# A change to a kernel

A Trainium2 kernel in raw Bass. Each change is traced through the code before it is run; then its result is given, and at the end why.

## The inputs

From the reference program:

~~~python
kernel_name = 'mk_seq_postln_d2_jaxref_r8_00c114'
~~~

The reference program's inputs, by name, type and shape:

~~~text
L0_attn_x: float32 [2, 1024, 256]
L0_attn_in_proj_w: float32 [1160, 256]
L0_attn_conv_w: float32 [640, 4]
L0_attn_conv_b: float32 [640]
L0_attn_dt_bias: float32 [8]
L0_attn_A_log: float32 [8]
L0_attn_D: float32 [8]
L0_attn_norm_w: float32 [512]
L0_attn_out_proj_w: float32 [256, 512]
L0_ffn_w1: float32 [704, 256]
L0_ffn_w2: float32 [704, 256]
L0_ffn_w3: float32 [256, 704]
L1_attn_W_qkv: float32 [256, 8192]
L1_attn_W_z: float32 [256, 4096]
L1_attn_W_b: float32 [256, 32]
L1_attn_W_a: float32 [256, 32]
L1_attn_conv_weight: float32 [8192, 4]
L1_attn_dt_bias: float32 [32]
L1_attn_A_log: float32 [32]
L1_attn_norm_w: float32 [128]
L1_attn_W_out: float32 [4096, 256]
L1_ffn_gate_w: float32 [704, 256]
L1_ffn_up_w: float32 [704, 256]
L1_ffn_down_w: float32 [256, 704]
L1_ffn_gate_s: float32 [704]
L1_ffn_up_s: float32 [704]
L1_ffn_down_s: float32 [256]
~~~

## The kernel

This version passes the check below. Parts that the changes do not touch are left out, as marked.

~~~python
from contextlib import ExitStack, contextmanager
import numpy as np
import concourse.bass as bass
from concourse import mybir
F32 = mybir.dt.float32
BF16 = mybir.dt.bfloat16
F32R = mybir.dt.float32r
I32 = mybir.dt.int32
ALU = mybir.AluOpType
ACT = mybir.ActivationFunctionType
AX = mybir.AxisListType.X
P = 128
B, L, D = 2, 1024, 256
KT = D // P
N = B * L
W = 512
C = 128
NC = L // C
# ... lines 19 to 21 left out
DI, DS, MH, HD = 512, 64, 8, 64
# ... lines 23 to 25 left out
HK, HV = 16, 32
HEADS = HK
R = HV // HK
U = NC * R
# ... lines 30 to 91 left out
def layernorm(nc, k, banks, r, x, part):
    G = r.shape[2] // W
    with ExitStack() as ctx:
# ... lines 95 to 99 left out
        with stage(nc, "mean_ready", "centred", "squared", "var_ready", "std_ready", "inv_ready",
# ... lines 101 to 122 left out
            def _(act):
                for g in range(G):
# ... lines 125 to 131 left out
                    act.activation(std[:, g % 2, :], banks[2 + g % 2][:, :], ACT.Sqrt,
                                   bias=k.eps5[:, :]).then_inc(std_ready, 1)
# ... lines 134 to 151 left out
def ffn(nc, k, banks, x, r, part, w_up, w_gate, w_down, ternary, scales=None):
    G = N // W
    with ExitStack() as ctx:
# ... lines 155 to 192 left out
        if ternary:
            size = sb("ffn_size", [P, 3])
            half = sb("ffn_half", [P, 2, 3])
# ... lines 196 to 333 left out
def projected_conv(nc, pairs, raw, steps, plain=()):
    S, T = len(steps), len(steps) + len(plain)
    with stage(nc, "product", "evacuated", "tapped", "ready", "chained") as (
# ... lines 337 to 349 left out
        def _(act):
# ... lines 351 to 354 left out
            for s, (w, cols, taps, bias, out) in enumerate(steps):
# ... lines 356 to 363 left out
                else:
                    act.activation(out, src, ACT.Identity, scale=taps[:, TAPS - 1:TAPS],
                                   bias=bias).then_inc(evacuated, 1)
# ... lines 367 to 376 left out
        def _(dve):
            n = 0
            for s, (w, cols, taps, bias, out) in enumerate(steps):
                m = w.shape[2]
                dve.wait_ge(evacuated, s + 1)
                for j in range(TAPS - 1):
                    if j:
                        dve.wait_ge(chained, n)
                    ins = dve.scalar_tensor_tensor(out=out, in0=raw[0:m, s % 2, j:j + L],
# ... lines 386 to 393 left out
def mamba_scalars(nc, k, banks, t, x):
    both = lambda ap: ap.rearrange("p (c b h) -> p c b h", b=B, h=MH)
    bias = t.per_head[:, 0, :].unsqueeze(1).unsqueeze(1).to_broadcast([P, NC, B, MH])
# ... lines 397 to 588 left out
def mamba(nc, k, banks, pairs, x, r, a):
    with ExitStack() as ctx:
        sb = lambda n, s: ctx.enter_context(nc.sbuf_tensor(n, s, F32))
        w = sb("m_w", [P, KT, MIN])
        wo = sb("m_wo", [P, DI // P, D])
# ... lines 594 to 601 left out
        S = sb("m_S", [DS, B, DI])
# ... lines 603 to 676 left out
S32 = 32
NB32 = C // S32
units = lambda m: m.rearrange("p c r l -> p (c r) l")
# ... lines 680 to 682 left out
def delta_scalars(nc, k, banks, t, a, x, b):
# ... lines 684 to 686 left out
    with stage(nc, "projected", "moved", "softened", "log_ready", "sums_ready", "rows_ready", "beta_exp",
# ... lines 688 to 706 left out
        def _(dve):
# ... lines 708 to 719 left out
            dve.tensor_scalar(t.beta[:, :, :], t.beta[:, :, :], 1.0, None, ALU.add).then_inc(step, 1)
# ... lines 721 to 726 left out
            for m in range(2):
                ins = dve.tensor_copy(t.rows[:, 0, m, :], banks[4 + m][:, 0:C])
            ins.then_inc(rows_moved, 1)
# ... lines 730 to 732 left out
        def _(act):
            act.wait_ge(moved, 1)
            act.activation(t.beta[:, :, :], t.beta[:, :, :], ACT.Exp, scale=-1.0).then_inc(beta_exp, 1)
            act.activation(t.u[:, 1, :, :], t.u[:, 0, :, :], ACT.Abs).then_inc(softened, 1)
            act.wait_ge(softened, 1)
            act.activation(t.u[:, 1, :, :], t.u[:, 1, :, :], ACT.Exp, scale=-1.0).then_inc(softened, 1)
            act.wait_ge(softened, 2)
            act.activation(t.u[:, 1, :, :], t.u[:, 1, :, :], ACT.Ln, bias=k.ones[:, 0:1]).then_inc(softened, 1)
            act.wait_ge(step, 4)
            for j, f in enumerate((NUPTO, AFTER, ALL)):
                act.activation(field(f), by_head(banks[1 + j][:, 0:NC * HV].rearrange("p (c h) -> p c h", h=HV)),
                               ACT.Exp).then_inc(softened, 1)
            act.wait_ge(rows_moved, 1)
            for m in range(2):
                ins = act.activation(t.rows[:, 1, m, :], banks[4 + m][:, 0:C], ACT.Exp)
            ins.then_inc(rows_moved, 1)
        @block.sync
        def _(sp):
            sp.wait_ge(rows_moved, 2)
            for f in range(2):
                for m in range(2):
                    sp.dma_start(a.rows[f, b, 4 * m:4 * m + 4, :, :].rearrange("c h l -> (c h) l"),
                                 t.rows[:, f, m, :]).then_inc(rows_stored, 16)
            sp.wait_ge(rows_stored, 64)
SEMAPHORES = (
    "keys_seen", "rest_ready", "news", "decayed", "news_moved", "state_add", "state_ready", "outs", "gated",
# ... lines 759 to 765 stand in the diff
class Step:
    def __init__(self, before, b, h, scan=False, follow=False, conv=False, past=False, load_wo=False, load_w=False):
        self.before, self.b, self.h, self.o = before, b, h, 1 - b
        self.hn = h if b == 0 else (h + 1 if h is not None else None)
        self.hc = h + 1 if h is not None else None
        self.scan, self.follow, self.conv, self.past = scan, follow, conv, past
        self.load_wo, self.load_w = load_wo, load_w
        names = []
        for c in range(NC):
            if scan:
# ... lines 776 to 778 left out
                    names.append(f"z{c + 1}")
            names += {0: ["nk", "nq"] if follow else [],
                      1: ["vt0", "vt1"] if follow else [],
                      2: (["vt2", "vt3"] if follow else []) + (["pyt0", "pyt1"] if past else []),
# ... lines 783 to 790 stand in the diff
        self.first = 1 if past else 0
        self.first_guess = 1 if follow or past else 0
        self.z = before.after if before else dict.fromkeys(SEMAPHORES, 0)
        here = dict.fromkeys(SEMAPHORES, 0)
        if scan:
            here.update(keys_seen=NC - 1, rest_ready=NC - 1, news=NC, decayed=NC - 1, news_moved=NC,
                        state_add=NC - 1, state_ready=NC - 1, outs=NC, gated=NC)
# ... lines 798 to 804 stand in the diff
        halves = int(past) + int(scan)
        sets = int(scan) + int(follow or past)
        here.update(y_squared=halves, y_summed=halves, var_ready=halves, y_normed=halves, guessed=sets,
                    newton=12 * sets, wo_in=16 if load_wo else 0, w_in=32 if load_w else 0)
        self.after = {n: self.z[n] + here[n] for n in SEMAPHORES}
def steps(nc, k, banks, t, a, x, *todo):
# ... lines 811 to 813 left out
    pair = lambda bank: bank[:, 0:R * P]
    flat = lambda m: m.rearrange("p r l -> p (r l)")
    wide = k.psum[:, 0:2, :].rearrange("p j l -> p (j l)")
    key, qe, V, K, PT, TT, mine, sc = ((lambda m: (lambda p: m[:, p]))(m) for m in (
        t.key, t.qe, t.V, t.K, t.PT, t.TT, t.mine, t.sc))
# ... lines 819 to 821 left out
    def since(eng, sem, n):
        if n > 0:
            eng.wait_ge(sem, n)
    with stage(nc, "spare_ready", "free6", "free7", *SEMAPHORES) as (
            block, spare_ready, free6, free7,
            keys_seen, rest_ready, news, decayed, news_moved, state_add, state_ready, outs, gated,
# ... lines 828 to 834 stand in the diff
        def _(sp):
            for it in plan:
                b, h, o, hn, hc, at, z, before = it.b, it.h, it.o, it.hn, it.hc, it.at, it.z, it.before
                scan, follow, conv, past = it.scan, it.follow, it.conv, it.past
                first, first_guess, load_wo, load_w = it.first, it.first_guess, it.load_wo, it.load_w
                spare = lambda n: banks[6 + at[n] % 2]
                given = lambda n: free[at[n] % 2]
                moved = lambda eng, n: eng.wait_ge(given(n), at[n] // 2 + 1)
                if follow:
                    since(sp, outs, z["outs"])
                    sp.dma_start(qe(o).rearrange("p c r l -> p c (r l)"),
                                 a.rows[1, o, :, bass.ds(R * hn, R), :].rearrange("c r l -> c (r l)").partition_broadcast(P)
                                 ).then_inc(decay_in, 16)
                    sp.dma_start(t.inv[:, :], a.seed).then_inc(seed_in, 16)
                    for q in range(NB32):
                        rows = slice(q * S32, (q + 1) * S32)
                        if q == 0:
                            sp.wait_ge(E_ready, z["E_ready"] + NC)
                        sp.dma_start(a.blocks[q].rearrange("u j i -> j u i"),
                                     units(t.E[:, :, :, :])[rows, :, rows]).then_inc(blocks_out, 16)
                    sp.wait_ge(blocks_out, z["blocks_out"] + 16 * NB32)
                    sp.wait_ge(spare_ready, at["nq"] + 1)
# ... lines 857 to 859 left out
                if load_wo:
                    if past:
                        sp.wait_ge(spare_ready, at["po1"] + 1)
                    sp.dma_start(t.wo[:, :, :], row(a.w_out, h).rearrange("o p k f -> p (o k) f")).then_inc(wo_in, 16)
                if conv:
                    if follow:
                        sp.wait_ge(PT_ready, z["PT_ready"] + 2)
# ... lines 867 to 869 left out
                if follow:
                    sp.wait_ge(solve_step, z["solve_step"] + STEPS)
                    for e in range(2):
                        sp.dma_start(a.solved.rearrange("q u (t e) i -> e (q u) t i", e=2)[e],
                                     t.inv[64 * e:64 * e + 64, :].rearrange("p (t i) -> p t i", i=S32)).then_inc(back_out, 16)
                    sp.wait_ge(back_out, z["back_out"] + 32)
                    for q in range(NB32):
                        rows = slice(q * S32, (q + 1) * S32)
                        sp.dma_start(t.TTc[rows, :, :], a.solved[q].rearrange("u k i -> k u i")).then_inc(back_in, 16)
                    for q in range(NB32):
                        rows = slice(q * S32, (q + 1) * S32)
# ... lines 881 to 896 left out
        def _(pool):
            for it in plan:
                b, h, o, hn, hc, at, z, before = it.b, it.h, it.o, it.hn, it.hc, it.at, it.z, it.before
                scan, follow, conv, past = it.scan, it.follow, it.conv, it.past
                first, first_guess, load_wo, load_w = it.first, it.first_guess, it.load_wo, it.load_w
                spare = lambda n: banks[6 + at[n] % 2]
                given = lambda n: free[at[n] % 2]
                moved = lambda eng, n: eng.wait_ge(given(n), at[n] // 2 + 1)
# ... lines 905 to 939 left out
                if follow:
# ... lines 941 to 943 left out
                    for r in range(R):
                        ins = pool.tensor_tensor(qe(o)[:, :, r, :], qe(o)[:, :, r, :], q, ALU.mult)
# ... lines 946 to 972 left out
        def _(pe):
            count = 0
            for it in plan:
                b, h, o, hn, hc, at, z, before = it.b, it.h, it.o, it.hn, it.hc, it.at, it.z, it.before
                scan, follow, conv, past = it.scan, it.follow, it.conv, it.past
                first, first_guess, load_wo, load_w = it.first, it.first_guess, it.load_wo, it.load_w
                spare = lambda n: banks[6 + at[n] % 2]
                given = lambda n: free[at[n] % 2]
                moved = lambda eng, n: eng.wait_ge(given(n), at[n] // 2 + 1)
                def take(name):
                    nonlocal count
                    assert at[name] == count, (name, names, count)
                    if count >= 2:
                        pe.wait_ge(free[count % 2], count // 2)
                    count += 1
                    return spare(name)
# ... lines 989 to 997 left out
                def gate(c):
# ... lines 999 to 1002 left out
                    mm.then_inc(spare_ready, 1)
# ... lines 1004 to 1011 left out
                def turn(name, parts):
# ... lines 1013 to 1015 left out
                    mm.then_inc(spare_ready, 1)
                def turn_y(name, half, i):
                    turn(name, [t.y[:, half, 2 * i + c, r * P:(r + 1) * P] for r in range(R) for c in range(2)])
                def project(name, i):
                    out = take(name)
                    for r in range(R):
                        mm = pe.matmul(out[:, :], t.wo[:, r, i * P:(i + 1) * P], t.yT[:, r, :], start=r == 0, stop=r == R - 1)
                    mm.then_inc(spare_ready, 1)
                for c in range(NC):
                    p = c % 2
                    if c == 0:
                        since(pe, w_in, z["w_in"])
                    if scan and c == 0:
                        gate(0)
                    if conv and c == 0:
                        piece(0, 0)
                        piece(0, 1)
                    if scan and c:
                        pe.wait_ge(state_ready, z["state_ready"] + c)
# ... lines 1035 to 1040 stand in the diff
                    if follow and c == 2:
                        pe.wait_ge(E_ready, z["E_ready"] + NC)
                        pe.wait_ge(silu_done, z["silu_done"] + 2)
                        gram(0, t.cq[:, :])
                    if follow and c == 3:
                        pe.wait_ge(PT_ready, z["PT_ready"] + 1)
                        gram(1, t.cq[:, :])
# ... lines 1048 to 1056 stand in the diff
                            pe.wait_ge(rest_ready, z["rest_ready"] + c)
                        rest = V(b)[:, 0, :] if c == 0 else t.rest[:, :]
                        for r in range(R):
                            mm = pe.matmul(banks[3][:, r * P:(r + 1) * P], TT(b)[:, c * R + r, :], rest[:, r * P:(r + 1) * P],
                                           start=True, stop=True)
                        mm.then_inc(news, 1)
                        if c:
                            pe.wait_ge(gated, z["gated"] + c)
# ... lines 1065 to 1070 stand in the diff
                        gram(0, key(o))
                    if conv and c and c % 2 == 0:
                        piece(c // 2, 2)
                        piece(c // 2, 3)
                    if scan and c < NC - 1:
                        pe.wait_ge(decayed, z["decayed"] + c + 1)
                        pe.matmul(pair(banks[2]), K(b)[:, c, :], t.Und[:, p, :], start=True, stop=True).then_inc(state_add, 1)
                    if scan:
                        if c == 0:
                            since(pe, gated, z["gated"])
                        pe.wait_ge(news_moved, z["news_moved"] + c + 1)
# ... lines 1082 to 1089 left out
                    if follow and c == 0:
                        out = take("nk")
                        pe.wait_ge(squared, z["squared"] + 1)
                        norm(out, t.E[:, 0:4, :, :].rearrange("p c r l -> p (c r l)")).then_inc(spare_ready, 1)
                    if conv and c == 0:
                        piece(0, 3)
                    if follow and c == 0:
                        out = take("nq")
                        pe.wait_ge(squared, z["squared"] + 2)
                        norm(out, t.blk[:, :]).then_inc(spare_ready, 1)
# ... lines 1100 to 1107 left out
                    if past and c == 3:
                        moved(pe, "pyt0")
                        moved(pe, "pyt1")
                        for i in range(KT):
                            project(f"po{i}", i)
                    if follow and c == 4:
                        for i in range(2):
                            turn(f"kt{i}", [cut(key(o), 4 * i + j) for j in range(4)])
                    if scan and c == 6:
                        pe.wait_ge(y_normed, z["y_normed"] + first + 1)
                        for i in range(2):
                            turn_y(f"yt{i}", 0, i)
# ... lines 1120 to 1166 stand in the diff
                b, h, o, hn, hc, at, z, before = it.b, it.h, it.o, it.hn, it.hc, it.at, it.z, it.before
                scan, follow, conv, past = it.scan, it.follow, it.conv, it.past
                first, first_guess, load_wo, load_w = it.first, it.first_guess, it.load_wo, it.load_w
                spare = lambda n: banks[6 + at[n] % 2]
                given = lambda n: free[at[n] % 2]
                moved = lambda eng, n: eng.wait_ge(given(n), at[n] // 2 + 1)
                def silu(i, dst, src):
                    act.activation(dst, src, ACT.Silu).then_inc(silu_done, 1)
                def square_y(n, half):
                    act.activation(t.yq[:, :], t.y[:, half, :, :].rearrange("p c u -> p (c u)"), ACT.Square).then_inc(y_squared, 1)
                def move_yT(name, i):
                    act.wait_ge(spare_ready, at[name] + 1)
                    act.activation(t.yT[:, :, 2 * i * C:2 * (i + 1) * C], spare(name).rearrange("p (r l) -> p r l", r=R),
                                   ACT.Copy, scale=t.nw[:, 0:1]).then_inc(given(name), 1)
                def gate(c):
                    act.wait_ge(spare_ready, at[f"z{c}"] + 1)
                    since(act, gated, z["gated"] + c - 1)
                    act.activation(t.z[:, c % 2, :], pair(spare(f"z{c}")), ACT.Silu).then_inc(given(f"z{c}"), 1)
                for c in range(NC):
                    p = c % 2
                    if follow and c == 0:
                        since(act, keys_seen, z["keys_seen"])
                        since(act, tapped, z["tapped"] - 3)
                        silu(0, key(o), t.ck[:, :])
                    if scan:
                        act.wait_ge(news, z["news"] + c + 1)
                        since(act, outs, z["outs"] + c - 1)
                    if scan and c < NC - 1:
                        for r in range(R):
                            ins = act.activation(t.Und[:, p, r * P:(r + 1) * P], banks[3][:, r * P:(r + 1) * P], ACT.Copy,
                                                 scale=sc(b)[:, 2, c, r:r + 1])
                        ins.then_inc(decayed, 1)
                    if scan:
# ... lines 1200 to 1205 stand in the diff
                    if scan and c == 0:
                        gate(0)
                    if follow and c == 0:
                        since(act, tapped, z["tapped"])
                        silu(1, t.cq[:, :], t.cq[:, :])
                        act.wait_ge(silu_done, z["silu_done"] + 2)
                        act.activation(t.blk[:, :], t.cq[:, :], ACT.Square).then_inc(squared, 1)
                    if past and c == 0:
                        since(act, gated, z["gated"])
                        square_y(0, 1)
                    if scan and c < NC - 1:
# ... lines 1217 to 1220 left out
                    if conv and c % 2 == 0:
# ... lines 1222 to 1225 left out
                        if follow:
                            if s == 1:
                                act.wait_ge(spare_ready, at["vt3"] + 1)
# ... lines 1229 to 1237 left out
                    if follow and c == 4:
                        for i in range(2):
                            act.wait_ge(spare_ready, at[f"kt{i}"] + 1)
                            act.activation(K(o)[:, 4 * i:4 * i + 4, :].rearrange("p c a -> p (c a)"), spare(f"kt{i}")[:, :],
                                           ACT.Copy).then_inc(given(f"kt{i}"), 1)
                    if scan and c == 4:
                        act.wait_ge(gated, z["gated"] + 4)
                        if past:
                            act.wait_ge(spare_ready, at["po1"] + 1)
                        square_y(first, 0)
                    if scan and c == 6:
                        act.wait_ge(y_summed, z["y_summed"] + first + 1)
                        for i in range(2):
# ... lines 1251 to 1276 stand in the diff
                b, h, o, hn, hc, at, z, before = it.b, it.h, it.o, it.hn, it.hc, it.at, it.z, it.before
                scan, follow, conv, past = it.scan, it.follow, it.conv, it.past
                first, first_guess, load_wo, load_w = it.first, it.first_guess, it.load_wo, it.load_w
                spare = lambda n: banks[6 + at[n] % 2]
                given = lambda n: free[at[n] % 2]
                moved = lambda eng, n: eng.wait_ge(given(n), at[n] // 2 + 1)
                def tap(s, j):
# ... lines 1284 to 1288 left out
                    dve.scalar_tensor_tensor(out=out[:, j:], in0=wide[:, 0:L - j], scalar=t.taps[:, s, TAPS - 1 - j:TAPS - j],
                                             in1=out[:, j:], op0=ALU.mult, op1=ALU.add).then_inc(
                                                 tapped if j == TAPS - 1 else chained, 1)
                def weigh(half, f, out, ready):
                    dve.wait_ge(grams, z["grams"] + (1 if f else 3) + half)
                    for c in range(4 * half, 4 * half + 4):
                        for r in range(R):
                            ins = dve.scalar_tensor_tensor(out=out[:, c, r, :], in0=cut(banks[5], c % 4),
                                                           scalar=t.sc[:, o, f, c, r:r + 1], in1=t.G[:, c, r, :],
                                                           op0=ALU.mult, op1=ALU.mult)
                        if f:
                            ins.then_inc(ready, 1)
                    if not f:
                        ins.then_inc(ready, 1)
                def guess(out, m):
                    return dve.tensor_scalar(out.bitcast(I32), m.bitcast(I32), -0.5, MAGIC, ALU.mult, ALU.add)
                def rms(n, var):
                    dve.wait_ge(y_squared, z["y_squared"] + n)
                    dve.tensor_reduce(t.ss[:, :], t.yq[:, :].rearrange("p (g u) -> p g u", u=P), AX, ALU.add).then_inc(y_summed, 1)
                    dve.wait_ge(y_summed, z["y_summed"] + n)
                    dve.tensor_scalar(var, t.ss[:, :], 1.0 / P, 1e-6, ALU.mult, ALU.add).then_inc(var_ready, 1)
                def move_v(m):
                    dve.wait_ge(spare_ready, at[f"vt{m}"] + 1)
                    for i in range(2):
                        c = 2 * m + i
                        ins = dve.tensor_scalar(V(o)[:, c, :], spare(f"vt{m}")[:, i * R * P:(i + 1) * R * P],
                                                t.root[:, c:c + 1], None, ALU.mult)
                    ins.then_inc(given(f"vt{m}"), 1)
                def add(name, i, at_col):
                    dve.wait_ge(spare_ready, at[name] + 1)
                    cols = t.acc[:, i, at_col:at_col + W]
                    dve.tensor_tensor(cols, cols, spare(name)[:, :], ALU.add).then_inc(given(name), 1)
                for c in range(NC):
                    p = c % 2
                    if scan and c:
                        dve.wait_ge(keys_seen, z["keys_seen"] + c)
                        dve.wait_ge(news, z["news"] + c)
                        for r in range(R):
                            ins = dve.scalar_tensor_tensor(out=t.rest[:, r * P:(r + 1) * P], in0=banks[2][:, r * P:(r + 1) * P],
# ... lines 1328 to 1333 stand in the diff
                        weigh(0, 0, PT(o), PT_ready)
                    if conv and c % 2:
                        tap(c // 2, 1)
                    if scan:
# ... lines 1338 to 1341 left out
                        elif c < NC - 1:
                            for r in range(R):
                                ins = dve.scalar_tensor_tensor(out=t.S[:, r, :], in0=t.S[:, r, :],
                                                               scalar=t.mine[:, b, ALL, c, r:r + 1],
                                                               in1=banks[2][:, r * P:(r + 1) * P], op0=ALU.mult, op1=ALU.add)
                            ins.then_inc(state_ready, 1)
                        dve.wait_ge(outs, z["outs"] + c + 1)
                        moved(dve, f"z{c}")
                        if past and c == 4:
                            dve.wait_ge(spare_ready, at["pyt1"] + 1)
# ... lines 1352 to 1356 left out
                    if follow and c == 0:
                        dve.wait_ge(spare_ready, at["nk"] + 1)
                        dve.wait_ge(mine_ready, z["mine_ready"] + 1)
                        dve.tensor_scalar(t.sums[:, 0, :], spare("nk")[:, 0:NC], 1e-6, None, ALU.add).then_inc(given("nk"), 1)
# ... lines 1361 to 1373 left out
                    if follow and c == 0:
                        dve.wait_ge(spare_ready, at["nq"] + 1)
                        dve.tensor_scalar(t.sums[:, 1, :], spare("nq")[:, 0:NC], 1e-6, float(P), ALU.add, ALU.mult
                                          ).then_inc(given("nq"), 1)
# ... lines 1378 to 1380 left out
                    if (follow or past) and c == 0:
                        guess(t.roots[:, :, :], t.sums[:, :, :]).then_inc(guessed, 1)
# ... lines 1383 to 1385 left out
                    if follow and c == 1:
                        dve.wait_ge(roots, z["roots"] + 1)
                        move_v(0)
                        move_v(1)
                    if follow and c == 3:
                        weigh(1, 0, PT(o), PT_ready)
                    if past and c == 3:
                        for i in range(KT):
                            add(f"po{i}", i, o * L + W)
                    if scan and c == 5:
                        rms(first + 1, t.var[:, :])
                        dve.wait_ge(var_ready, z["var_ready"] + first + 1)
                        guess(t.rstd[:, :], t.var[:, :]).then_inc(guessed, 1)
                    if follow and c == 6:
                        dve.wait_ge(back_in, z["back_in"] + 16 * 2 * NB32)
                        for q, at_col in ((0, 0), (1, S32), (2, 0)):
# ... lines 1402 to 1425 stand in the diff
        sb = lambda n, s: ctx.enter_context(nc.sbuf_tensor("d_" + n, s, F32))
        t.acc = sb("acc", [P, KT, N])
        t.tab = sb("tab", [P, B, HK, FIELDS, NC, R])
        t.taps_all = sb("taps_all", [P, HK, 4, TAPS])
        t.nw = sb("nw", [P, 1])
        t.w, t.wz, t.wo = sb("w", [P, KT, 4 * P]), sb("wz", [P, KT, R * P]), sb("wo", [P, R, D])
        t.far = sb("far", [P, P])
        with ExitStack() as early:
# ... lines 1434 to 1437 left out
            t.rows = sb2("rows", [P, 2, 2, C])
            t.eye = sb2("eye", [P, 2, S32 // 2, S32])
            with stage(nc, "loaded", "decayed", "zeroed", "eye_drawn", "eye_stored") as (
                    block, loaded, decayed, zeroed, eye_drawn, eye_stored):
                @block.sync
                def _(sp):
# ... lines 1444 to 1449 left out
                    for e in range(2):
                        half = slice(64 * e, 64 * e + 64)
                        sp.dma_start(a.seed[half], t.eye[half, e, :, :].rearrange("p t i -> p (t i)")).then_inc(eye_stored, 16)
# ... lines 1453 to 1455 left out
                def _(act):
                    act.wait_ge(loaded, 80)
                    act.activation(t.nega[:, :], t.heads[:, 1, :], ACT.Exp).then_inc(decayed, 1)
# ... lines 1459 to 1477 left out
        t.taps, t.ngc = sb("taps", [P, 4, TAPS]), sb("ngc", [P, NC, R])
        t.mine, t.sc = sb("mine", [P, B, FIELDS, NC, R]), sb("sc", [P, B, 3, NC, R])
        t.ik, t.root, t.iq = sb("ik", [P, NC]), sb("root", [P, NC]), sb("iq", [P, B, NC])
        t.sums, t.roots, t.spare = (sb(n, [P, 3, NC]) for n in ("sums", "roots", "spare"))
# ... lines 1482 to 1485 left out
        t.V, t.TT = sb("V", [P, B, NC, R * P]), sb("TT", [P, B, U, C])
        t.G, t.E = sb("G", [P, NC, R, C]), sb("E", [P, NC, R, C])
        t.Tc, t.TTc = sb("Tc", [P, U, 64]), sb("TTc", [P, U, S32])
        t.blk, t.inv, t.prod = sb("blk", [P, S32 * S32]), sb("inv", [P, S32 * S32 // 2]), sb("prod", [P, S32 * S32 // 2])
        t.X64, t.X32 = t.blk[:, :].rearrange("p (u i) -> p u i", i=64), t.prod[:, :].rearrange("p (u i) -> p u i", i=S32)
        t.y, t.yq = sb("y", [P, 2, NC // 2, R * P]), sb("yq", [P, NC // 2 * R * P])
        t.yT = t.yq[:, :].rearrange("p (r l) -> p r l", r=R)
        t.z, t.rest = sb("z", [P, 2, R * P]), sb("rest", [P, R * P])
        t.Un, t.Und, t.S = sb("Un", [P, 2, R * P]), sb("Und", [P, 2, R * P]), sb("S", [P, R, P])
# ... lines 1495 to 1517 left out
        k.upto, k.after, k.later_block = sb("upto", [P, P]), sb("after", [P, P]), sb("later_block", [P, P])
# ... lines 1519 to 1524 left out
        banks = [k.psum[:, i, :] for i in range(8)]
# ... lines 1526 to 1552 left out
def layout(i):
    t = lambda m: np.ascontiguousarray(np.asarray(m).T)
    g = {n: np.asarray(v) for n, v in i.items()}
    rows = lambda *v: np.ascontiguousarray(np.broadcast_to(np.stack(v), (P, len(v), len(v[0]))))
# ... lines 1557 to 1583 left out
def build(nc, arrays, parts="mfdg"):
# ... lines 1585 to 1594 left out
    a.rows = nc.dram_tensor("rows", (2, B, NC, HV, C), F32, kind="Internal").ap()
# ... lines 1596 to 1608 left out
~~~

## The check

Each version is built for the chip and then run in the instruction-level simulator with its race detector on. The run must end, and the outputs must be finite and agree with the reference within bounds. A version can fail by a data race, a semaphore race, a deadlock, NaN or inf, wrong values, a read of memory that it has not written, or a refusal by the build. The simulator fills memory that was never written with NaN and refuses most reads of bytes that still belong to an earlier tile.

## Change 1, to the kernel above

~~~diff
--- before.py
+++ after.py
@@ -759,7 +759,7 @@
     "silu_done", "squared", "scales", "grams", "E_ready", "PT_ready",
     "mine_ready", "taps_ready", "ngc_ready", "rows_in", "decay_in", "qe_ready", "masked", "G_ready",
     "product", "started", "chained", "tapped", "blocks_out", "blocks_in", "seed_in", "solve_step",
-    "back_out", "back_in", "turned", "y_moved",
+    "back_out", "back_in", "turned", "joined", "x_moved", "y_moved", "t_moved",
     "y_squared", "y_summed", "var_ready", "guessed", "roots", "newton", "y_normed", "wo_in", "w_in")
 STEPS = 2 * (S32 - 1)
 BODY = 3
@@ -783,8 +783,7 @@
                       3: ["po0", "po1"] if past else [],
                       4: ["kt0", "kt1"] if follow else [],
                       6: (["yt0", "yt1"] if scan else []) + (["x32"] if follow else []),
-                      7: (["y32"] if follow else []) + (["o0", "o1"] if scan else [])
-                      + (["x64a", "x64b", "t64a", "t64b"] if follow else [])}.get(c, [])
+                      7: (["y32"] if follow else []) + (["o0", "o1"] if scan else [])}.get(c, [])
         base = before.uses if before else 0
         self.at = {n: base + i for i, n in enumerate(names)}
         self.uses = base + len(names)
@@ -798,7 +797,7 @@
         if follow:
             here.update(silu_done=4, squared=2, scales=2, grams=4, E_ready=NC, PT_ready=2,
                         mine_ready=1, decay_in=16, qe_ready=1, blocks_out=16 * NB32, blocks_in=32, seed_in=16,
-                        solve_step=STEPS, back_out=32, back_in=32 * NB32, turned=1, y_moved=1, roots=1)
+                        solve_step=STEPS, back_out=32, back_in=32 * NB32, turned=1, joined=4, x_moved=3, y_moved=1, t_moved=3, roots=1)
         if conv:
             here.update(taps_ready=1, ngc_ready=1, rows_in=16, masked=2, G_ready=2, product=4, started=4,
                         chained=8, tapped=4)
@@ -828,7 +827,7 @@
             silu_done, squared, scales, grams, E_ready, PT_ready,
             mine_ready, taps_ready, ngc_ready, rows_in, decay_in, qe_ready, masked, G_ready,
             product, started, chained, tapped, blocks_out, blocks_in, seed_in, solve_step,
-            back_out, back_in, turned, y_moved,
+            back_out, back_in, turned, joined, x_moved, y_moved, t_moved,
             y_squared, y_summed, var_ready, guessed, roots, newton, y_normed, wo_in, w_in):
         free = (free6, free7)
         @block.sync
@@ -1035,6 +1034,16 @@
                         if c > 1:
                             pe.wait_ge(rest_ready, z["rest_ready"] + c - 1)
                         pe.matmul(pair(banks[2]), cut(key(b), c), flat(t.S[:, :, :]), start=True, stop=True).then_inc(keys_seen, 1)
+                    if follow and c == 7:
+                        out = take("y32")
+                        pe.wait_ge(x_moved, z["x_moved"] + 1)
+                        moved(pe, "x32")
+                        for u in range(U):
+                            to = slice(u * S32, (u + 1) * S32)
+                            pe.matmul(banks[5][32:64, to], t.TTc[32:64, u, :], t.X32[32:64, u, :], start=True, stop=True)
+                            pe.matmul(out[64:96, to], t.X32[96:128, u, :], t.TTc[96:128, u, :], start=True, stop=True)
+                            mm = pe.matmul(banks[5][0:32, to], t.X32[32:64, u, :], t.TTc[32:64, u, :], start=True, stop=True)
+                        mm.then_inc(spare_ready, 1)
                     if follow and c == 1:
                         pe.wait_ge(E_ready, z["E_ready"] + NC // 2)
                         gram(1, key(o))
@@ -1048,9 +1057,8 @@
                     if conv and c and c % 2 == 0:
                         piece(c // 2, 0)
                         piece(c // 2, 1)
-                    if scan and c == 0:
-                        since(pe, free6, (it.before.uses + 1) // 2 if before else 0)
-                        since(pe, free7, it.before.uses // 2 if before else 0)
+                    if c == 0:
+                        since(pe, t_moved, z["t_moved"])
                     if scan:
                         since(pe, news_moved, z["news_moved"] + c)
                         if c:
@@ -1065,6 +1073,11 @@
                             for r in range(R):
                                 pe.matmul(banks[4][:, r * P:(r + 1) * P], qe(b)[:, c, r, :], t.S[:, r, :],
                                           start=r == 0, stop=False)
+                    if scan and c == 7:
+                        moved(pe, "yt0")
+                        moved(pe, "yt1")
+                        since(pe, wo_in, z["wo_in"] + (16 if load_wo else 0))
+                        project("o0", 0)
                     if follow and c == 0:
                         since(pe, PT_ready, z["PT_ready"])
                         pe.wait_ge(silu_done, z["silu_done"] + 1)
@@ -1120,47 +1133,47 @@
                     if follow and c == 6:
                         out = take("x32")
                         pe.wait_ge(turned, z["turned"] + 1)
-                        for g in (0, 2):
-                            lo, hi = slice(g * S32, (g + 1) * S32), slice((g + 1) * S32, (g + 2) * S32)
-                            for u in range(U):
-                                mm = pe.matmul(out[hi, u * S32:(u + 1) * S32], units(t.E[:, :, :, :])[lo, u, hi],
-                                               t.Tc[lo, u, 0:S32], start=True, stop=True)
+                        since(pe, PT_ready, z["PT_ready"] + 2)
+                        for u in range(U):
+                            to = slice(u * S32, (u + 1) * S32)
+                            pe.matmul(banks[5][32:64, to], units(t.E[:, :, :, :])[0:32, u, 32:64], t.Tc[0:32, u, 0:S32],
+                                      start=True, stop=True)
+                            mm = pe.matmul(out[96:128, to], units(t.E[:, :, :, :])[64:96, u, 96:128], t.Tc[64:96, u, 0:S32],
+                                           start=True, stop=True)
                         mm.then_inc(spare_ready, 1)
                     if follow and c == 7:
-                        out = take("y32")
-                        moved(pe, "x32")
-                        for g in (0, 2):
-                            lo, hi = slice(g * S32, (g + 1) * S32), slice((g + 1) * S32, (g + 2) * S32)
-                            for u in range(U):
-                                if g == 0:
-                                    pe.matmul(out[hi, u * S32:(u + 1) * S32], t.TTc[hi, u, :], t.X32[hi, u, :],
-                                              start=True, stop=True)
-                                mm = pe.matmul(out[lo, u * S32:(u + 1) * S32], t.X32[hi, u, :], t.TTc[hi, u, :],
-                                               start=True, stop=True)
-                        mm.then_inc(spare_ready, 1)
+                        lo, hi = slice(0, 64), slice(64, 128)
+                        def x64(bank, u):
+                            return pe.matmul(bank[hi, u % 8 * 64:(u % 8 + 1) * 64], units(t.E[:, :, :, :])[lo, u, hi],
+                                             t.Tc[lo, u, :], start=True, stop=True)
+                        def t64(bank, u):
+                            return pe.matmul(bank[lo, u % 8 * 64:(u % 8 + 1) * 64], t.X64[hi, u, :], TT(o)[hi, u, hi],
+                                             start=True, stop=True)
+                        pe.wait_ge(y_moved, z["y_moved"] + 1)
+                        pe.wait_ge(t_moved, z["t_moved"] + 1)
+                        for u in range(8):
+                            mm = x64(banks[5], u)
+                        mm.then_inc(joined, 1)
                     if scan and c == 7:
-                        moved(pe, "yt0")
-                        moved(pe, "yt1")
-                        since(pe, wo_in, z["wo_in"] + (16 if load_wo else 0))
-                        for i in range(KT):
-                            project(f"o{i}", i)
+                        out = take("o1")
+                        pe.matmul(out[:, :], t.wo[:, 0, P:2 * P], t.yT[:, 0, :], start=True, stop=False)
                     if follow and c == 7:
-                        lo, hi = slice(0, 64), slice(64, 128)
-                        pe.wait_ge(y_moved, z["y_moved"] + 1)
-                        for i, name in enumerate(("x64a", "x64b")):
-                            out = take(name)
-                            for u in range(8):
-                                mm = pe.matmul(out[hi, u * 64:(u + 1) * 64], units(t.E[:, :, :, :])[lo, 8 * i + u, hi],
-                                               t.Tc[lo, 8 * i + u, :], start=True, stop=True)
-                            mm.then_inc(spare_ready, 1)
-                        moved(pe, "y32")
-                        for i, name in enumerate(("t64a", "t64b")):
-                            out = take(name)
-                            moved(pe, ("x64a", "x64b")[i])
-                            for u in range(8):
-                                mm = pe.matmul(out[lo, u * 64:(u + 1) * 64], t.X64[hi, 8 * i + u, :],
-                                               TT(o)[hi, 8 * i + u, hi], start=True, stop=True)
-                            mm.then_inc(spare_ready, 1)
+                        pe.wait_ge(x_moved, z["x_moved"] + 2)
+                        if scan:
+                            pe.wait_ge(news_moved, z["news_moved"] + NC)
+                        for u in range(8):
+                            mx = x64(banks[3], 8 + u)
+                            if u == 7:
+                                mx.then_inc(joined, 1)
+                            mt = t64(banks[5], u)
+                        mt.then_inc(joined, 1)
+                    if scan and c == 7:
+                        pe.matmul(out[:, :], t.wo[:, 1, P:2 * P], t.yT[:, 1, :], start=False, stop=True).then_inc(spare_ready, 1)
+                    if follow and c == 7:
+                        pe.wait_ge(x_moved, z["x_moved"] + 3)
+                        for u in range(8):
+                            mm = t64(banks[3], 8 + u)
+                        mm.then_inc(joined, 1)
         @block.scalar
         def _(act):
             for it in plan:
@@ -1200,6 +1213,7 @@
                         act.activation(t.Un[:, p, :], pair(banks[3]), ACT.Copy).then_inc(news_moved, 1)
                     if c == 0:
                         since(act, spare_ready, before.uses if before else 0)
+                        since(act, joined, z["joined"])
                     if follow and c == 0:
                         act.wait_ge(silu_done, z["silu_done"] + 1)
                         act.activation(t.E[:, 0:4, :, :].rearrange("p c r l -> p (c r l)"), key(o), ACT.Square).then_inc(squared, 1)
@@ -1251,26 +1265,31 @@
                             move_yT(f"yt{i}", i)
                     if follow and c == 6:
                         act.wait_ge(spare_ready, at["x32"] + 1)
-                        for g in (1, 3):
-                            rows = slice(g * S32, (g + 1) * S32)
-                            ins = act.activation(t.X32[rows, :, :], spare("x32")[rows, :].rearrange("p (u i) -> p u i", i=S32),
-                                                 ACT.Copy)
-                        ins.then_inc(given("x32"), 1)
+                        for rows, bank in ((slice(32, 64), banks[5]), (slice(96, 128), spare("x32"))):
+                            act.activation(t.X32[rows, :, :], bank[rows, :].rearrange("p (u i) -> p u i", i=S32),
+                                           ACT.Copy).then_inc(x_moved if rows.start == 32 else given("x32"), 1)
+                    def exps(first_unit, end):
+                        for u in range(first_unit, end):
+                            g = units(t.G[:, :, :, :])[:, u, :]
+                            ins = act.activation(g, g, ACT.Exp, bias=t.ngc[:, u // R, u % R:u % R + 1])
+                        return ins
+                    def move_x64(n, bank):
+                        act.wait_ge(joined, z["joined"] + n + 1)
+                        act.activation(t.X64[64:128, 8 * n:8 * n + 8, :], bank[64:128, :].rearrange("p (u i) -> p u i", i=64),
+                                       ACT.Copy).then_inc(x_moved, 1)
                     if conv and c == 7:
                         act.wait_ge(ngc_ready, z["ngc_ready"] + 1)
+                        act.wait_ge(masked, z["masked"] + 1)
+                        exps(0, U // 2).then_inc(G_ready, 1)
                         act.wait_ge(masked, z["masked"] + 2)
-                    for half in range(2):
-                        if conv and c == 7:
-                            for u in range(U // 2 * half, U // 2 * (half + 1)):
-                                g = units(t.G[:, :, :, :])[:, u, :]
-                                ins = act.activation(g, g, ACT.Exp, bias=t.ngc[:, u // R, u % R:u % R + 1])
-                            ins.then_inc(G_ready, 1)
-                        if follow and c == 7 and half == 0:
-                            for i, name in enumerate(("x64a", "x64b")):
-                                act.wait_ge(spare_ready, at[name] + 1)
-                                act.activation(t.X64[64:128, 8 * i:8 * i + 8, :],
-                                               spare(name)[64:128, :].rearrange("p (u i) -> p u i", i=64),
-                                               ACT.Copy).then_inc(given(name), 1)
+                    if follow and c == 7:
+                        move_x64(0, banks[5])
+                    if conv and c == 7:
+                        exps(U // 2, U // 2 + 3)
+                    if follow and c == 7:
+                        move_x64(1, banks[3])
+                    if conv and c == 7:
+                        exps(U // 2 + 3, U).then_inc(G_ready, 1)
         @block.vector
         def _(dve):
             for it in plan:
@@ -1328,6 +1347,12 @@
                                                            scalar=t.mine[:, b, NUPTO, c, r:r + 1],
                                                            in1=V(b)[:, c, r * P:(r + 1) * P], op0=ALU.mult, op1=ALU.add)
                         ins.then_inc(rest_ready, 1)
+                    if follow and c == 7:
+                        dve.wait_ge(spare_ready, at["y32"] + 1)
+                        grid, grid5 = (m.rearrange("p (u i) -> p u i", i=S32) for m in (spare("y32"), banks[5]))
+                        dve.tensor_copy(t.Tc[32:64, :, 0:S32], grid5[32:64]).then_inc(y_moved, 1)
+                        dve.tensor_copy(TT(o)[0:32, :, 32:64], grid5[0:32]).then_inc(t_moved, 1)
+                        dve.tensor_copy(TT(o)[64:96, :, 96:128], grid[64:96]).then_inc(given("y32"), 1)
                     if follow and c == 1:
                         weigh(1, 1, t.E, E_ready)
                     if follow and c == 2:
@@ -1402,24 +1427,22 @@
                             rows = slice(q * S32, (q + 1) * S32)
                             ins = dve.transpose(t.Tc[rows, :, at_col:at_col + S32], t.TTc[rows, :, :])
                         ins.then_inc(turned, 1)
-                    if follow and c == 7:
-                        dve.wait_ge(spare_ready, at["y32"] + 1)
-                        grid = spare("y32").rearrange("p (u i) -> p u i", i=S32)
-                        dve.tensor_copy(t.Tc[32:64, :, 0:S32], grid[32:64]).then_inc(y_moved, 1)
-                        dve.tensor_copy(TT(o)[0:32, :, 32:64], grid[0:32])
-                        dve.tensor_copy(TT(o)[64:96, :, 96:128], grid[64:96]).then_inc(given("y32"), 1)
                     if conv and c == 7:
                         tap(3, 2)
                     if scan and c == 7:
-                        for i in range(KT):
-                            add(f"o{i}", i, b * L)
+                        add("o0", 0, b * L)
                     if conv and c == 7:
                         tap(3, 3)
+                    def move_t64(i, bank):
+                        dve.wait_ge(joined, z["joined"] + i + 3)
+                        dve.tensor_copy(TT(o)[0:64, 8 * i:8 * i + 8, 64:128],
+                                        bank[0:64, :].rearrange("p (u i) -> p u i", i=64)).then_inc(t_moved, 1)
                     if follow and c == 7:
-                        for i, name in enumerate(("t64a", "t64b")):
-                            dve.wait_ge(spare_ready, at[name] + 1)
-                            dve.tensor_copy(TT(o)[0:64, 8 * i:8 * i + 8, 64:128],
-                                            spare(name)[0:64, :].rearrange("p (u i) -> p u i", i=64)).then_inc(given(name), 1)
+                        move_t64(0, banks[5])
+                    if scan and c == 7:
+                        add("o1", 1, b * L)
+                    if follow and c == 7:
+                        move_t64(1, banks[3])
 def delta(nc, k, banks, x, a):
     t = Names()
     with ExitStack() as ctx:
~~~

### Trace

1. The diff, hunk by hunk.
 - `SEMAPHORES`: adds `joined`, `x_moved`, `t_moved`.
 - Names at c=7: drops `x64a, x64b, t64a, t64b`; leaves `y32`, `o0`, `o1`.
 - `here`: joined=4, x_moved=3, t_moved=3 under `follow`.
 - Unpacking order: matches the tuple.
 - PE, c=7 early: `y32` into banks[5][0:64] and the spare bank's rows 64:96.
 - PE, c=0: the free6/free7 waits become `t_moved >= z`.
 - PE, c=7: `project("o0", 0)` moves ahead.
 - PE, c=6 and 7: x32 split over banks 5 and spare; x64 and t64 in banks 5 and 3; `o1` split around them.
 - ACT, c=0: waits for `joined`.
 - ACT, c=6 and 7: X32 moves, exps cut up, X64 moves.
 - DVE: y32 copies moved early; o0, t64(0), o1, t64(1).

2. Counts per follow step. `joined`: x64 into bank 5, x64 into bank 3, t64 into bank 5, t64 into bank 3, so 4. `x_moved`: X32 rows 32:64 and two X64 moves, so 3. `t_moved`: the [0:32] copy and two t64 copies, so 3. All agree with `here`. `move_t64(i)` waits for joined z+3 and z+4, the third and fourth increments.

3. Row tiles sharing a bank. In x32, bank 5 gets row tile 0 and the spare bank row tile 64. In y32, both bank 5 outputs come from row tile 32 and the spare output from row tile 96. The later x64 into bank 5 uses rows 0:64, after `y_moved` +1 and `t_moved` +1, so the y32 matmuls have finished. The interleaved loop sends x64 to bank 3 and t64 to bank 5. The Trainium skill states that different row tiles must not write one bank together; none do here.

4. Bank 5 against its readers. Grams: `since(pe, PT_ready, z["PT_ready"] + 2)` follows `weigh(1, 0, ...)`, the last printed reader. ACT reads rows 32:64 before `x_moved` +1, and PE rewrites them after that wait. DVE reads rows 0:64 before `t_moved` +1. ACT reads rows 64:128 before `x_moved` +2, which precedes t64 into bank 5.

5. Bank 3. `pe.wait_ge(news_moved, z["news_moved"] + NC)` comes after ACT's last `Un` copy, so x64 may overwrite it. t64 into bank 3 waits for `x_moved` +3. In the next step, `t_moved >= z` at c=0 stands before the news matmul and before gram(0). Both banks are drained by then.

6. Does the early y32 deadlock in a scan step? At c=7 PE issues keys_seen 7 first, so DVE's `rest` wait can pass. Then y32 needs x_moved +1 and x32's free count, both from ACT at c=6. DVE's y32 copies stand before its `outs` wait, and PE's outs at c=7 do not need them. `take("o1")` waits for y32's release, already queued on DVE. No printed cycle is visible.

7. The removed waits. `moved(pe, "y32")` stood before the t64 loops. It covered this copy, which alone releases y32:
 `dve.tensor_copy(TT(o)[64:96, :, 96:128], grid[64:96]).then_inc(given("y32"), 1)`.
 t64 reads `TT(o)[hi, u, hi]`, partitions 64:128, columns 64:128, which includes those bytes. What orders them now?

8. In a scan step take y32 = n, o0 = n+1, o1 = n+2. `take("o1")` waits `free[count % 2] >= (n+2)//2 = n//2 + 1`. That is exactly y32's release, and PE reaches it before t64. The scan step is closed by `take`.

9. In a step with follow but no scan, o0 and o1 are not in the names and `take("o1")` is skipped. PE's printed waits before t64 into bank 5 are y_moved +1, t_moved +1 and x_moved +2. `y_moved` is on DVE copy one and `t_moved` +1 on copy two; copy three comes after both. Waiting for an earlier instruction on DVE's queue says nothing about a later one.

10. Could `x_moved` +2 carry the order through ACT? `move_x64(0, banks[5])` waits for `joined` +1, PE's own increment, which needs only copies one and two. With conv, ACT also waits for `ngc_ready` and `masked`; their producers are left out, but nothing printed ties them to copy three. The u=0 read of TT rows 64:96, columns 96:128 is therefore unordered against DVE's write.

11. Does such a step exist? `follow` builds TT(o), V(o) and PT(o) for the other batch's head `hn`. For b=1, o=0 and hn=h+1, so head 0 of batch 0 needs a preceding step with no head to scan. The code is written for it: `if scan:` inside `if follow and c == 7`, and `names` with scan and follow separate. The plan's own lines are left out, but the first scan could not otherwise read a built TT.

12. The remaining places. `t.blk` aliases X64; in the next step ACT's `since(act, joined, z["joined"])` at c=0 comes before the square that overwrites `t.blk`, and before E is overwritten there. In o1, `start=True, stop=False` then `stop=True` stays in its own bank. DVE issues copy three before the t64 copies, so the next step's `t_moved >= z` covers the whole of TT.

13. Weighing. Scan steps look sound because `take("o1")` stands in for the removed wait. The opening follow step lacks it, leaving PE's t64 read of TT(o)[64:96, :, 96:128] unordered with DVE's third copy. Timing would likely give right bytes, since eight matmuls and an ACT copy intervene, but the race detector goes by ordering. The forecast is a data race there; the remaining doubt lies in the left-out plan and producers.

Verdict before the run: it fails with a data race (chance of passing: 17 in 100).

### Result

The version failed with a data race.

~~~text
RaceCondition: Single-core race (core 0)
READ(d_TT) without proper synchronization with prior op WRITE(d_TT) which is DVE instruction #434, but this READ is only synchronized with DVE instructions through #433.
Prior Instruction I-3014 : DVE TensorCopy out=[dt.float32@d_TT_set+262240:[[4096, 32], [128, 16], [1, 32]]] in=[dt.float32@psum_set+265728:[[4096, 32], [1, 512]]]  update:S[free7]++1
Current Instruction I-2793 :  PE Matmult out=[dt.float32@psum_set+2560:[[4096, 64], [1, 64]]] in=[dt.float32@d_TT_set+262208:[[4096, 64], [1, 64]], dt.float32@d_blk_set+65536:[[1024, 64], [1, 64]]] start_tensor_calc=True stop_tensor_calc=True tile_size=(64, 64) tile_position=(64, 0) 
~~~

## Trying a fix

Steps 9 and 10 found this fault. DVE #434 is copy three, `TT(o)[64:96, :, 96:128]`, read from bank 7 and signalled by `free7`; #433 is copy two. The current `Matmult` is t64 at u=0 into bank 5. PE needs y32's release before t64 in every follow step, without a scan's `take`.

~~~diff
--- before.py
+++ after.py
@@ -1160,4 +1160,5 @@
                     if follow and c == 7:
                         pe.wait_ge(x_moved, z["x_moved"] + 2)
+                        moved(pe, "y32")
                         if scan:
                             pe.wait_ge(news_moved, z["news_moved"] + NC)
~~~

`moved(pe, "y32")` waits for the release that copy three carries, so both t64 loops come after all three copies. DVE reaches that copy once y32 is done, without t64, so no cycle arises. In a scan step `take("o1")` has already met the same count. No total changes. The remaining risk is a second race hidden behind this one, in the new use of banks 3 and 5 or in the removed waits at c=0; the printed orderings there look complete. Chance of passing: 85 in 100.

The patched version passed the check.

The pass confirms that copy three's release was the missing order, and that no second fault lay behind it under the check; the patched version was not run on a chip. The wait cures the fault. In a follow step without scan it also holds back the first x64 into `banks[3]`, which does not need copy three. The printed code shows no other place to mend.

## Why change 1 failed

Before the change `moved(pe, "y32")` stood between the x64 loops and the t64 loops, in steps with and without a scan, and its count sat on the last of DVE's three copies. The deciding rule, that only a semaphore wait orders two engines, comes from the Trainium skill's architecture page, which calls unsynchronised access a real hazard. A chip could read stale bytes, though timing may hide it (not run).

The trace in hindsight. Steps 7 to 10 decided it, and they hold. Step 11 inferred the follow step without scan while the plan is left out; the printed free7, batch 0 offset and bank 7 fit y32 as use 9 of an opening step (nk, nq, four vt, two kt and x32 are uses 0 to 8), but do not name the step. Step 10 left the producers of `ngc_ready` and `masked` open; the message settles that they give PE no order past #433. The patched version's pass shows that the simulator met no other fault, such as the deadlock step 6 looked for.

To carry over. When a wait is dropped because other waits seem to imply it, check which instruction in the producer's run each remaining semaphore sits on, and check it again for iterations where a conditional block holding a substitute wait is skipped.
